# A change to a kernel

A Trainium2 kernel in Tile. Each change is traced through the code before it is run; then its result is given, and at the end why.

## The kernel

This version passes the check below. Parts that the changes do not touch are left out, as marked.

~~~python
from contextlib import ExitStack
import concourse.bass as bass
import concourse.tile as tile
from concourse import mybir
from concourse.masks import make_identity
from concourse._compat import with_exitstack
F32 = mybir.dt.float32
F32R = mybir.dt.float32r
BF16 = mybir.dt.bfloat16
I32 = mybir.dt.int32
U16 = mybir.dt.uint16
F16 = mybir.dt.float16
AF = mybir.ActivationFunctionType
ALU = mybir.AluOpType
AX = mybir.AxisListType
PSUM = bass.MemoryType.PSUM
P = 128
NEG = -(2.0**100)
MASKED = -(2.0**98)
LOWEST = -3.0e38
FAR = 2.0**100
OPEN = 2.0**98
# ... lines 23 to 29 stand in the diff
STEPS_APART = 9
LN_EPS = 1e-5
BN_EPS = 1e-3
@with_exitstack
def gnn_stack(ctx: ExitStack, tc: tile.TileContext, x, adj, k1, b1, g1, be1, k2, b2, g2, be2,
              w1, a1, e0, e1, e2, e3, w3, a3, out):
    nc = tc.nc
    B, N, D = x.shape
    NB = N // P
    C0 = k1.shape[1]
    CB = C0 // P
    HW = 512
    NH = N // HW
    HB = HW // P
    WX = D + 1
    WG = HW // WX
    const = ctx.enter_context(tc.tile_pool(name="const", bufs=1))
# ... lines 47 to 50 left out
    def ps_small(name):
        return ps_big(name)[:, :HW]
    ident = const.tile([P, P], F32, name="ident")
    make_identity(nc, ident)
    ident_h = const.tile([P, P], F16, name="ident_h")
    nc.vector.tensor_copy(ident_h, ident)
    ones = const.tile([P, P], F32, name="ones")
    nc.vector.memset(ones, 1.0)
    mhalf = const.tile([P, NB], F32, name="mhalf")
    nc.vector.memset(mhalf, -0.5)
    bn2 = const.tile([P, 2], F32, name="bn2")
    flag = const.tile([1, 1], I32, name="flag")
# ... lines 63 to 69 stand in the diff
        dst = pool.tile([P, P], F32, name=name)
        nc.vector.tensor_copy(dst, t[:, :P])
        return dst
    def people_weights(sp, tag=""):
        k1_sb = sp.tile([P, C0], F32, name=f"k1_sb{tag}")
        nc.scalar.dma_start(k1_sb, k1)
        k2_sb = sp.tile([P, CB, P], F32, name=f"k2_sb{tag}")
        nc.scalar.dma_start(k2_sb, k2.rearrange("(cb c) o -> c cb o", c=P))
        cols1 = sp.tile([P, 3, CB], F32, name=f"cols1{tag}")
        for n, v in enumerate((b1, g1, be1)):
            nc.scalar.dma_start(cols1[:, n, :], v.rearrange("(cb c) -> c cb", c=P))
        cols2 = sp.tile([P, 3], F32, name=f"cols2{tag}")
# ... lines 82 to 93 stand in the diff
    nc.scalar.dma_start(w3_sb, w3)
    a1_sb = sp.tile([P, 2], F32, name="a1_sb")
    nc.scalar.dma_start(a1_sb, a1.rearrange("(t o) -> o t", o=P))
    a3_sb = sp.tile([P, 2], F32, name="a3_sb")
    nc.scalar.dma_start(a3_sb, a3.rearrange("(t o) u -> o (t u)", o=P))
    edge = const.tile([P, 4], F32, name="edge")
    for n, v in enumerate((e0, e1, e2, e3)):
        nc.scalar.dma_start(edge[:, n : n + 1], v)
    edge_n = const.tile([P, 1], F32, name="edge_n")
    nc.vector.tensor_scalar_mul(edge_n, edge[:, 0:1], -1.0)
    w1t = transposed(sp, w1_sb, "w1t")
    w3t = transposed(sp, w3_sb, "w3t")
    def score_weights(w_in_out, w_out_in, a_sb, name):
# ... lines 107 to 111 left out
        cols = const.tile([P, 1], F32, name=f"{name}_c")
        nc.vector.tensor_copy(cols, t[:, 1:2])
        wide = const.tile([P, P], F32, name=f"{name}_w")
        nc.vector.tensor_scalar_mul(wide, ones, cols)
        ext_p = const.tile([P, WX + 1], F32, name=f"{name}_xp")
# ... lines 117 to 120 left out
        nc.vector.tensor_scalar_mul(wide_p, ones, ext_p[:, P + 1 : P + 2])
        sq = sp.tile([P, P], F32, name=f"{name}_sq")
        nc.vector.tensor_tensor(sq, w_in_out, w_in_out, ALU.mult)
        t = ps_small(f"{name}_norm")
        nc.tensor.matmul(t[:, :P], ones, sq, start=True, stop=True)
        norm = sp.tile([P, 1], F32, name=f"{name}_n")
        nc.vector.tensor_reduce(norm, t[:, :P], AX.X, ALU.max)
# ... lines 128 to 137 stand in the diff
        for n in range(NB):
            nc.vector.bn_stats(st[:, n, :], xs[:, n, :])
# ... lines 140 to 146 stand in the diff
        nc.vector.scalar_tensor_tensor(sh, mv[:, :, 0], -1.0, rstd, ALU.mult, ALU.mult)
        return rstd, sh
    banks.close()
    with tc.tile_pool(name="bank", bufs=2, space=PSUM) as bank, \
            tc.tile_pool(name="pair", bufs=3, space=PSUM) as pair, tc.tile_pool(name="pf", bufs=2) as pf, tc.tile_pool(name="pf_a", bufs=4 * NB) as pf_a, \
            tc.tile_pool(name="pf_t", bufs=2 * NB) as pf_t:
        def rows_of(t):
            return t.rearrange("p (k d) -> p k d", d=D)
        def ps_bank(name, dtype=F32, cols=HW):
            return bank.tile([P, cols], dtype, tag="bank", name=name)
        def in_halves(dst, src, w):
            hi, lo = dst[:, :, :w], dst[:, :, w : 2 * w]
            nc.scalar.activation(hi, src, AF.Copy, scale=1.0 / LEFT)
            nc.vector.scalar_tensor_tensor(lo, hi, -LEFT, src, ALU.mult, ALU.add)
# ... lines 161 to 163 left out
        def bring(b, res):
            res["x"] = pf.tile([P, N], F32, tag="xb", bufs=3, name=f"xb{b}")
            nc.sync.dma_start(rows_of(res["x"]), x[b].rearrange("(k p) d -> p k d", p=P))
            res["a"] = []
            for j in range(NB):
                a = pf_a.tile([P, N], F16, tag="a", name=f"a{b}_{j}")
                nc.gpsimd.dma_start(a, adj[b, j * P : (j + 1) * P, :])
                res["a"].append(a)
        def load(b, res, behind):
            xb = res["x"]
            x3 = rows_of(xb)
            with tc.issue_after(behind) if behind else ExitStack():
                rstd, sh = normed(x3, pf, f"a{b}")
# ... lines 177 to 183 stand in the diff
            res["h"] = hx
        def turned(b, res):
            deg = pf.tile([P, NB], F32, tag="deg", name=f"deg{b}")
            res["at"] = []
            for i in range(NB):
                t = ps_bank(f"at{b}_{i}", F16, N)
                for j in range(NB):
                    nc.tensor.transpose(t[:, j * P : (j + 1) * P],
                                        res["a"][j][:, i * P : (i + 1) * P], ident_h)
                at = pf_t.tile([P, N], F16, tag="at", name=f"att{b}_{i}")
                nc.scalar.activation(at, t, AF.Square, accum_out=deg[:, i : i + 1])
                res["at"].append(at)
                nc.sync.dma_start(at_far[b][i], at)
# ... lines 197 to 202 stand in the diff
                nc.tensor.matmul(acc, left[m][:, n * P : (n + 1) * P], right[:, m, :],
                                 start=(m == 0), stop=(m == NB - 1))
        def first_product(b, res):
            r = pf.tile([P, NB, D], F32, tag="r", name=f"r{b}")
            count = pf.tile([P, NB], F32, tag="count", name=f"count{b}")
            for c in range(0, NB, 2):
                t = pair.tile([P, 2, HW], F32, tag="pair", name=f"racc{b}_{c}")
                for k in range(2):
                    product(t[:, k, : 2 * D + 1], res["a"], c + k, res["h"])
                last = joined(r[:, c : c + 2], t, D)
                nc.vector.tensor_tensor(count[:, c : c + 2], res["deg"][:, c : c + 2], t[:, :, 2 * D],
                                        ALU.subtract)
            res["last"] = last
            many = pf.tile([P, NB], F32, tag="many", name=f"many{b}")
# ... lines 217 to 277 stand in the diff
    t = ps_small("odd_ps")
    nc.tensor.transpose(t[:1, :P], odd_p, ident)
# ... lines 280 to 287 stand in the diff
                nc.gpsimd.tensor_scalar_add(v, var, BN_EPS)
                rs = pn.tile([P, n], F32, name=f"{name}_r")
                nc.gpsimd.tensor_tensor(rs, v, mhalf[:, :n], ALU.pow)
                return rs
            mv1 = pn.tile([P, CB, 2], F32, name="mv1")
            for cb in range(CB):
                nc.vector.bn_aggr(mv1[:, cb, :], st1[:, cb, :, :].rearrange("p n s -> p (n s)"))
            mean1 = pn.tile([P, CB], F32, name="mean1")
            nc.vector.tensor_tensor(mean1, mv1[:, :, 0], cols1[:, 0, :], ALU.add)
            s1 = pn.tile([P, CB], F32, name="s1")
            nc.vector.tensor_tensor(s1, rstd_of(mv1[:, :, 1], CB, "bn1"), cols1[:, 1, :], ALU.mult)
            v1 = pn.tile([P, CB], F32, name="v1")
            nc.vector.tensor_tensor(v1, cols1[:, 0, :], mean1, ALU.subtract)
            nc.vector.tensor_tensor(v1, v1, s1, ALU.mult)
            nc.vector.tensor_tensor(v1, v1, cols1[:, 2, :], ALU.add)
            kc_ps, u_ps = ps_small("kc_ps"), ps_small("u_ps")
            for cb in range(CB):
                k1s = pn.tile([P, P], F32, name=f"k1s{cb}")
# ... lines 306 to 311 left out
            kc = pn.tile([P, P], F32, name="kc")
# ... lines 313 to 316 left out
            for b in range(B):
# ... lines 318 to 325 left out
                people = people_of(b, pnx)
                nc.scalar.copy(people, t)
                done(b, people)
            mv2 = pn.tile([P, 2], F32, name="mv2")
            nc.vector.bn_aggr(mv2, st2.rearrange("p n s -> p (n s)"))
            mean2 = pn.tile([P, 1], F32, name="mean2")
            nc.vector.tensor_tensor(mean2, mv2[:, 0:1], cols2[:, 0:1], ALU.add)
            nc.vector.tensor_tensor(bn2[:, 0:1], rstd_of(mv2[:, 1:2], 1, "bn2"), cols2[:, 1:2], ALU.mult)
            c2 = pn.tile([P, 1], F32, name="c2")
            nc.vector.tensor_tensor(c2, cols2[:, 0:1], mean2, ALU.subtract)
            nc.vector.tensor_tensor(c2, c2, bn2[:, 0:1], ALU.mult)
            nc.vector.tensor_tensor(bn2[:, 1:2], c2, cols2[:, 2:3], ALU.add)
    def general():
        xg = [arm.enter_context(tc.tile_pool(name=f"keep{b}", bufs=1)).tile([P, N], F32, name=f"xg{b}")
              for b in range(B)]
# ... lines 341 to 347 stand in the diff
            for n in range(NB):
                nc.vector.bn_stats(st[:, n, :], xs[:, n, :])
            for n in range(NB):
                nc.vector.bn_aggr(mv[:, n, :], st[:, n, :])
            va = pool.tile([P, NB], F32, tag="ln_va", name=f"va_{tagged}")
            nc.gpsimd.tensor_scalar_add(va, mv[:, :, 1], LN_EPS)
            rstd = pool.tile([P, NB], F32, tag="ln_rs", name=f"rs_{tagged}")
            nc.gpsimd.tensor_tensor(rstd, va, mhalf, ALU.pow)
            sh = pool.tile([P, NB], F32, tag="ln_sh", name=f"sh_{tagged}")
            nc.vector.scalar_tensor_tensor(sh, mv[:, :, 0], -1.0, rstd, ALU.mult, ALU.mult)
            h = pool.tile([P, NB, D], F32, tag="h", bufs=h_bufs, name=f"h_{tagged}")
            for n in range(NB):
                nc.scalar.activation(h[:, n, :], xs[:, n, :], AF.Relu,
                                     bias=sh[:, n : n + 1], scale=rstd[:, n : n + 1])
            return h
        qt = sp.tile([NB, B, P], F32, name="qt")
        with tc.tile_pool(name="pa", bufs=2) as pa, tc.tile_pool(name="pa_rows", bufs=10) as rows:
            def load(b):
                xb = pa.tile([P, NB, D], F32, tag="xb", name=f"xb{b}")
# ... lines 367 to 369 left out
                    a = rows.tile([P, N], I32, tag="adj", name=f"adj{b}_{j}")
# ... lines 371 to 380 left out
            for b in range(B):
# ... lines 382 to 424 left out
                for cb in range(CB):
                    for hf in range(NH):
# ... lines 427 to 429 left out
                        nc.vector.bn_stats(st1[:, cb, b * NH + hf, :], t)
                gacc = ps_big(f"gacc{b}")
                for i in range(NB):
                    for hf in range(NH):
                        nc.tensor.matmul(gacc[:, hf * HW : (hf + 1) * HW], r[:, i, :],
                                         wt[i][:, hf * HW : (hf + 1) * HW],
                                         start=(i == 0), stop=(i == NB - 1))
                nc.scalar.copy(xg[b], gacc)
                t = ps_small(f"qt{b}")
                nc.tensor.transpose(t[:NB, :P], q, ident)
                nc.vector.tensor_copy(qt[:, b, :], t[:NB, :P])
        def spread_q(b, u, pool):
            qx = pool.tile([NB, NB, P], F32, tag="qx", name=f"qx{b}")
# ... lines 443 to 449 stand in the diff
        code_p = arm.enter_context(tc.tile_pool(name="code", bufs=2 * NB))
        def attend(b, layer, values, score, finish):
            sums = pb.tile([P, NB], F32, tag="sums", name=f"sums{b}_{layer}")
            tops = pb.tile([P, NB], F32, tag="tops", name=f"tops{b}_{layer}")
            pts = {}
            def turn(n, p):
                hf, k = divmod(n, HB)
                if k == 0:
                    pts[hf] = pb.tile([P, NB, HW], F32, tag="pt", name=f"pt{b}_{layer}_{hf}")
                t = ps_big(f"ptp{b}_{layer}_{n}")
                for m in range(NB):
                    nc.tensor.transpose(t[:, m * P : (m + 1) * P], p[:, m * P : (m + 1) * P], ident)
                nc.scalar.copy(pts[hf][:, :, k * P : (k + 1) * P], t.rearrange("p (m n) -> p m n", n=P))
            def gather(hf):
                acc = ps_small(f"acc{b}_{layer}_{hf}")
                for m in range(NB):
                    nc.tensor.matmul(acc, values[:, m, :], pts[hf][:, m, :],
                                     start=(m == 0), stop=(m == NB - 1))
                ot = pb.tile([P, HW], F32, tag="ot", name=f"ot{b}_{layer}_{hf}")
                nc.scalar.copy(ot, acc)
                t = ps_small(f"on{b}_{layer}_{hf}")
                for k in range(HB):
                    nc.tensor.transpose(t[:, k * P : (k + 1) * P], ot[:, k * P : (k + 1) * P], ident)
                sl = slice(hf * HB, (hf + 1) * HB)
                rc = pb.tile([P, HB], F32, tag="rc", name=f"rc{b}_{layer}_{hf}")
                nc.vector.reciprocal(rc, sums[:, sl])
                finish(hf, t.rearrange("p (k d) -> p k d", d=D), rc, tops[:, sl])
            last = None
            for n in range(NB + 1):
# ... lines 479 to 485 left out
                last = (n, p)
# ... lines 487 to 505 left out
        def gat(b, layer, xs, codes, weights, masked, finish):
# ... lines 507 to 510 left out
            src = pb.tile([P, NB], F32, tag="src", name=f"src{b}_{layer}")
# ... lines 512 to 528 left out
            dst = pb.tile([P, N], F32, tag="ht", bufs=3, name=f"dst{b}_{layer}")
# ... lines 530 to 541 left out
        def add_people(b):
            xb = rows.tile([P, N], F32, tag="z", bufs=4, name=f"xc{b}")
# ... lines 544 to 550 left out
        def layers(b):
            add_people(b)
            xs = xg[b].rearrange("p (k d) -> p k d", d=D)
# ... lines 554 to 556 left out
                    a = rows.tile([P, N], I32, tag="adj", name=f"ad{b}_{n}")
# ... lines 558 to 571 left out
            def score2(n, top, tagged):
                c = codes(n)
                hk = pb.tile([P, 4, P], F32, tag="hk", name=f"hk{tagged}")
                for k in range(4):
                    nc.scalar.activation(hk[:, k, :], ht[:, n * P : (n + 1) * P], AF.Copy,
                                         scale=edge[:, k : k + 1])
# ... lines 578 to 602 left out
            def finish3(hf, o, rc, top):
# ... lines 604 to 609 left out
                xh = xs[:, hf * HB : (hf + 1) * HB, :]
                nc.vector.scalar_tensor_tensor(m, m, -1.0, xh, ALU.add, ALU.add)
                nc.vector.scalar_tensor_tensor(xh, y, 0.0, m, ALU.max, ALU.add)
                nc.sync.dma_start(
                    out[b, hf * HW : (hf + 1) * HW, :].rearrange("(k p) d -> p k d", p=P), xh)
            yield from gat(b, 3, xs, codes, gat3, ALU.is_le, finish3)
        behind = 6
        running, b = [], 0
        while running or b < B:
            if b < B and len(running) < 2 and (not running or running[0][1] > behind):
                running.append([layers(b), 0])
                b += 1
            for r in list(running):
# ... lines 623 to 650 stand in the diff
    HW = 512
    NH = N // HW
    HB = HW // P
    WX = D + 1
    WS = D + 2
    WG = HW // WS
    with ExitStack() as ctx:
        big = ctx.enter_context(tc.tile_pool(name="big_p", bufs=3, space=PSUM))
        small = ctx.enter_context(tc.tile_pool(name="small_p", bufs=2, space=PSUM))
        pc = ctx.enter_context(tc.tile_pool(name="pc", bufs=2))
        wide_at = pc.tile([1, 2 * B], F32, bufs=1, name="wide_at")
# ... lines 662 to 668 left out
        def ps_small(name):
            return small.tile([P, HW], F32, tag="small", name=name)
# ... lines 671 to 674 left out
        def norm(b, layer, xs, res):
            tg = f"{b}_{layer}"
            st = pc.tile([P, NB, 6], F32, tag="ln_st", bufs=3, name=f"st{tg}")
            mv = pc.tile([P, NB, 2], F32, tag="ln_mv", bufs=3, name=f"mv{tg}")
# ... lines 679 to 682 left out
            va = pc.tile([P, NB], F32, tag="ln_va", name=f"va{tg}")
# ... lines 684 to 690 left out
            for n in range(NB):
                nc.scalar.activation(h[:, n, :], xs[:, n, :], AF.Relu,
                                     bias=sh[:, n : n + 1], scale=rstd[:, n : n + 1])
# ... lines 694 to 701 left out
        def gat(b, layer, xs, weights, finish):
            w, wsrc = weights
            tg = f"{b}_{layer}"
            res = {}
            yield from norm(b, layer, xs, res)
            ht = res["ht"]
            wx = pc.tile([P, NB, WS], F32, tag="wx", name=f"wx{tg}")
# ... lines 709 to 720 left out
            tj = pc.tile([P, NB], F32, tag="tj", name=f"tj{tg}")
# ... lines 722 to 727 left out
            sr = pc.tile([P, N], F32, tag="sr", bufs=2, name=f"sr{tg}")
# ... lines 729 to 745 left out
            uv = pc.tile([P, 2, NB], F32, tag="uv", name=f"uv{tg}")
            nc.scalar.activation(uv[:, 0, :], nt, AF.Exp, bias=top[:, 0:1], scale=-1.0)
            nc.scalar.activation(uv[:, 1, :], nt, AF.Exp, bias=slope_top, scale=-SLOPE)
            nc.vector.tensor_scalar_mul(uv, uv, LEFT * LEFT)
            z = pc.tile([P, NB], F32, tag="z", name=f"z{tg}")
            nc.vector.tensor_scalar(z, s, top[:, 0:1], None, ALU.subtract)
            zl = pc.tile([P, NB], F32, tag="zl", name=f"zl{tg}")
            nc.vector.scalar_tensor_tensor(zl, z, SLOPE, z, ALU.mult, ALU.max)
            row = pc.tile([P, 2, NB], F32, tag="row", name=f"row{tg}")
            nc.vector.tensor_tensor(row[:, 0, :], z, zl, ALU.subtract)
            nc.vector.scalar_tensor_tensor(row[:, 1, :], z, SLOPE, zl, ALU.mult, ALU.subtract)
            nc.scalar.activation(row, row, AF.Exp)
# ... lines 758 to 782 stand in the diff
                nc.vector.scalar_tensor_tensor(px[:, :, WX:], px[:, :, :WX], -LEFT, f, ALU.mult, ALU.add)
                pieces.append(px)
                yield
            def products(hf):
                yy = y_tile(f"yy{tg}_{hf}")[:, : HB * 2 * WX].rearrange("p (k c) -> p k c", c=2 * WX)
                for k in range(HB):
                    i = hf * HB + k
                    t = ps_big(f"av{tg}_{i}").rearrange("p (n c) -> p n c", c=HW)
                    for n in range(2):
                        for j in range(NB):
                            nc.tensor.matmul(t[:, n, : 2 * WX], parts[hf][n][j][:, k * P : (k + 1) * P], pieces[n][:, j, :],
                                             start=(j == 0), stop=(j == NB - 1))
                    nc.scalar.mul(yy[:, k, :], t[:, 0, : 2 * WX], row[:, 0, i : i + 1])
# ... lines 796 to 809 left out
        def attend(b, layer, values, score, finish):
# ... lines 811 to 813 left out
            def turn(n, p):
                hf, k = divmod(n, HB)
                if k == 0:
                    pts[hf] = pc.tile([P, NB, HW], F32, tag="pt", bufs=1, name=f"pt{b}_{layer}_{hf}")
                t = ps_big(f"ptp{b}_{layer}_{n}")
                for m in range(NB):
                    nc.tensor.transpose(t[:, m * P : (m + 1) * P], p[:, m * P : (m + 1) * P], ident)
                nc.scalar.copy(pts[hf][:, :, k * P : (k + 1) * P], t.rearrange("p (m n) -> p m n", n=P))
            def gather(hf):
                acc = ps_small(f"acc{b}_{layer}_{hf}")
                for m in range(NB):
                    nc.tensor.matmul(acc, values[:, m, :], pts[hf][:, m, :],
                                     start=(m == 0), stop=(m == NB - 1))
                ot = pc.tile([P, HW], F32, tag="ot", bufs=2, name=f"ot{b}_{layer}_{hf}")
                nc.scalar.copy(ot, acc)
                t = ps_small(f"on{b}_{layer}_{hf}")
                for k in range(HB):
                    nc.tensor.transpose(t[:, k * P : (k + 1) * P], ot[:, k * P : (k + 1) * P], ident)
                sl = slice(hf * HB, (hf + 1) * HB)
# ... lines 833 to 863 stand in the diff
                for k in range(HB):
                    n = hf * HB + k
                    nc.vector.scalar_tensor_tensor(xs[:, n, :], o[:, k, :D], rc[:, k : k + 1],
                                                   xs[:, n, :], ALU.mult, ALU.add)
            yield from gat(b, 1, xs, gat1, added)
            res = {}
            yield from norm(b, 2, xs, res)
            h, ht = res["h"], res["ht"]
            hk = pc.tile([P, N], F32, tag="ht", bufs=5, name=f"hk{b}")
# ... lines 873 to 882 stand in the diff
                                     ht[:, hf * HW : (hf + 1) * HW], start=True, stop=True)
                y = y_tile(f"z{tagged}")[:, :N]
                nc.vector.tensor_tensor_reduce(y, t, mask, 1.0, HIGHEST, ALU.add, ALU.min, accum_out=low)
                nc.vector.scalar_tensor_tensor(y, y, SLOPE, y, ALU.mult, ALU.min)
                nm = pc.tile([P, 1], F32, tag="nm", bufs=8, name=f"nm{tagged}")
                nc.vector.scalar_tensor_tensor(nm, low, SLOPE, low, ALU.mult, ALU.min)
                return y, nm
            yield from attend(b, 2, h, score2, added)
            def finish3(hf, o, rc):
                y = pc.tile([P, HB, D], F32, tag="ot", bufs=2, name=f"y{b}_{hf}")
                for k in range(HB):
                    nc.vector.tensor_scalar_mul(y[:, k, :], o[:, k, :D], rc[:, k : k + 1])
                m = pc.tile([P, HB, D], F32, tag="ot", bufs=2, name=f"m{b}_{hf}")
                nc.vector.tensor_scalar_min(m, y, 0.0)
                nc.scalar.activation(m, m, AF.Exp)
                xh = xs[:, hf * HB : (hf + 1) * HB, :]
                nc.vector.scalar_tensor_tensor(m, m, -1.0, xh, ALU.add, ALU.add)
                nc.vector.scalar_tensor_tensor(xh, y, 0.0, m, ALU.max, ALU.add)
                nc.sync.dma_start(
                    out[b, hf * HW : (hf + 1) * HW, :].rearrange("(k p) d -> p k d", p=P), xh)
# ... lines 903 to 909 stand in the diff
                r[1] += 1
                if next(r[0], r) is r:
                    running.remove(r)
        wide = pc.tile([1, 1], F32, bufs=1, name="wide")
        nc.vector.tensor_reduce(wide, wide_at, AX.X, ALU.max)
        nc.vector.tensor_copy(flag, wide)
_INS = ['x', 'adj', 'L0_gnn_kernel_1', 'L0_gnn_bias_1', 'L0_gnn_gamma_1', 'L0_gnn_beta_1',
        'L0_gnn_kernel_2', 'L0_gnn_bias_2', 'L0_gnn_gamma_2', 'L0_gnn_beta_2', 'L1_gnn_W', 'L1_gnn_a',
        'L2_gnn_a_0', 'L2_gnn_a_1', 'L2_gnn_a_2', 'L2_gnn_a_3', 'L3_gnn_W', 'L3_gnn_a']
def kernel(**inputs):
# ... lines 920 to 926 left out
    for name in _INS:
        a = _np.ascontiguousarray(inputs[name])
        arrays[f"in_{name}_dram"] = a
        args.append(nc.dram_tensor(f"in_{name}_dram", a.shape, _mybir.dt.from_np(a.dtype), kind="ExternalInput").ap())
    shape = inputs['x'].shape
    args.append(nc.dram_tensor("out_0_dram", shape, _mybir.dt.float32, kind="ExternalOutput").ap())
# ... lines 933 to 936 left out
~~~

## The check

Each version is built for the chip and then run in the instruction-level simulator with its race detector on. The run must end, and the outputs must be finite and agree with the reference within bounds. A version can fail by a data race, a semaphore race, a deadlock, NaN or inf, wrong values, a read of memory that it has not written, or a refusal by the build. The simulator fills memory that was never written with NaN and refuses most reads of bytes that still belong to an earlier tile. Tile gives a tile its slot at its first write; tiles of one tag take their slots in the order in which the code first writes them, while other ready work may be reordered; a deadlock over slots is found when the kernel is built.

## Change 1, to the kernel above

~~~diff
--- before.py
+++ after.py
@@ -23,7 +23,6 @@
 HIGHEST = 3.0e38
 SLOPE = 0.2
 LEFT = 2.0**11
-UP = 2.0**10
 MOST = 31.0
 WIDEST = 10.0
 STREAMS = 4
@@ -63,7 +62,10 @@
     far = ctx.enter_context(tc.tile_pool(name="far", bufs=1, space=bass.MemoryType.DRAM))
     g_far = [far.tile([P, N], F32, name=f"g_far{b}") for b in range(B)]
     at_far = [far.tile([NB, P, N], F16, name=f"at_far{b}") for b in range(B)]
-    people_far = [far.tile([P, N], F32, name=f"people_far{b}") for b in range(B)]
+    plain = ExitStack()
+    kept = plain.enter_context(tc.tile_pool(name="kept", bufs=1))
+    q_keep = kept.tile([P, B, NB], F32, name="q_keep")
+    people = [kept.tile([P, P], F32, name=f"people{n}") for n in range(3)]
     def transposed(pool, src, name):
         t = ps_small(f"{name}_ps")
         nc.tensor.transpose(t[:, :P], src, ident)
@@ -82,12 +84,10 @@
         for n, v in enumerate((b2, g2, be2)):
             nc.scalar.dma_start(cols2[:, n : n + 1], v.rearrange("(c o) -> c o", o=1))
         k1t = [transposed(sp, k1_sb[:, cb * P : (cb + 1) * P], f"k1t{cb}{tag}") for cb in range(CB)]
-        st1 = sp.tile([P, CB, B * NH, 6], F32, name=f"st1{tag}")
-        return k1_sb, k2_sb, k1t, cols1, cols2, st1
+        return k1_sb, k2_sb, k1t, cols1, cols2
     stat = ExitStack()
     sp = stat.enter_context(tc.tile_pool(name="stat", bufs=1))
     first = people_weights(sp)
-    k1_sb, st1 = first[0], first[5]
     w1_sb = sp.tile([P, P], F32, name="w1_sb")
     nc.scalar.dma_start(w1_sb, w1)
     w3_sb = sp.tile([P, P], F32, name="w3_sb")
@@ -128,10 +128,14 @@
         return (ext, wide), (ext_p, wide_p), norm
     gat1, gat1_p, norm1 = score_weights(w1t, w1_sb, a1_sb, "gat1")
     gat3, gat3_p, norm3 = score_weights(w3_sb, w3t, a3_sb, "gat3")
-    q_all = sp.tile([B, N], F32, name="q_all")
-    odd = sp.tile([P, 2 * B * NB + 2], F32, name="odd")
+    odd = sp.tile([P, 3 * B * NB + 2], F32, name="odd")
     for n, norm in enumerate((norm1, norm3)):
-        nc.vector.tensor_scalar(odd[:, 2 * B * NB + n : 2 * B * NB + n + 1], norm, MOST**2 / D, None, ALU.is_gt)
+        nc.vector.tensor_scalar(odd[:, 3 * B * NB + n : 3 * B * NB + n + 1], norm, MOST**2 / D, None, ALU.is_gt)
+    gram_r = sp.tile([P, 2 * D + 2], F32, name="gram_r")
+    gram_g = sp.tile([P, 2 * D + 5], F32, name="gram_g")
+    for t in (gram_r, gram_g):
+        nc.gpsimd.memset(t, 0.0)
+    centre = sp.tile([P, D], F32, name="centre")
     def normed(xs, pool, tagged):
         st = pool.tile([P, NB, 6], F32, tag="ln_st", name=f"st_{tagged}")
         mv = pool.tile([P, NB, 2], F32, tag="ln_mv", name=f"mv_{tagged}")
@@ -140,7 +144,7 @@
         for n in range(NB):
             nc.vector.bn_aggr(mv[:, n, :], st[:, n, :])
         va = pool.tile([P, NB], F32, tag="ln_va", name=f"va_{tagged}")
-        nc.gpsimd.tensor_scalar_add(va, mv[:, :, 1], LN_EPS)
+        nc.gpsimd.tensor_scalar(va, mv[:, :, 1], LN_EPS, LEFT**-2, ALU.add, ALU.mult)
         rstd = pool.tile([P, NB], F32, tag="ln_rs", name=f"rs_{tagged}")
         nc.gpsimd.tensor_tensor(rstd, va, mhalf, ALU.pow)
         sh = pool.tile([P, NB], F32, tag="ln_sh", name=f"sh_{tagged}")
@@ -177,7 +181,14 @@
             for n in range(NB):
                 nc.scalar.activation(x3[:, n, :], x3[:, n, :], AF.Identity, bias=sh[:, n : n + 1],
                                      scale=rstd[:, n : n + 1])
-            nc.vector.tensor_scalar(xb, xb, 0.0, LEFT, ALU.max, ALU.mult)
+            if b == 0:
+                nc.vector.tensor_scalar_max(xb, xb, 0.0)
+                t = ps_bank("centre_ps")
+                for n in range(NB):
+                    nc.tensor.matmul(t[:, :D], ones, x3[:, n, :], start=(n == 0), stop=(n == NB - 1))
+                nc.scalar.activation(centre, t[:, :D], AF.Copy, scale=1.0 / N)
+            nc.vector.scalar_tensor_tensor(x3, x3, 0.0, centre.unsqueeze(1).to_broadcast([P, NB, D]),
+                                           ALU.max, ALU.subtract)
             hx = pf.tile([P, NB, 2 * D + 1], F16, tag="hx", name=f"hx{b}")
             in_halves(hx, x3, D)
             nc.gpsimd.memset(hx[:, :, 2 * D :], 1.0)
@@ -197,6 +208,9 @@
             rdeg = pf.tile([P, NB], F32, tag="rdeg", name=f"rdeg{b}")
             nc.vector.tensor_scalar_max(rdeg, deg, 0.5)
             nc.vector.reciprocal(rdeg, rdeg)
+            nc.vector.tensor_scalar_mul(rdeg, rdeg, LEFT)
+            o = (2 * B + b) * NB
+            nc.vector.tensor_scalar(odd[:, o : o + NB], deg, 0.5, None, ALU.is_lt)
             res["deg"], res["rdeg"] = deg, rdeg
         def product(acc, left, n, right):
             for m in range(NB):
@@ -217,61 +231,72 @@
             nc.vector.tensor_scalar(many, res["deg"], N + 0.5, None, ALU.is_gt)
             nc.vector.scalar_tensor_tensor(odd[:, b * NB : (b + 1) * NB], count, 0.5, many, ALU.is_gt, ALU.max)
             nc.vector.tensor_tensor(r, r, res["rdeg"].unsqueeze(2).to_broadcast([P, NB, D]), ALU.mult)
-            res["r"] = r
-            rd = pf.tile([P, NB], F32, tag="rd", name=f"rd{b}")
-            nc.vector.tensor_scalar_mul(rd, res["rdeg"], LEFT * UP)
             rr = pf.tile([P, NB, WX], F32, tag="rr", bufs=1, name=f"rr{b}")
-            nc.vector.tensor_tensor(rr[:, :, :D], r, rd.unsqueeze(2).to_broadcast([P, NB, D]), ALU.mult)
-            nc.vector.tensor_copy(rr[:, :, D], rd)
+            nc.vector.tensor_tensor(rr[:, :, :D], r, res["rdeg"].unsqueeze(2).to_broadcast([P, NB, D]), ALU.mult)
+            nc.vector.tensor_scalar_mul(rr[:, :, D], res["rdeg"], LEFT)
             rx = pf.tile([P, NB, 2 * WX], F16, tag="rx", name=f"rx{b}")
             in_halves(rx, rr, WX)
             res["rx"] = rx
-        def rows_turned(dst, src, name, scale=1.0):
+            rh = pf.tile([P, NB, 2 * D + 1], F16, tag="rh", name=f"rh{b}")
+            in_halves(rh, r, D)
+            nc.gpsimd.memset(rh[:, :, 2 * D :], 1.0)
+            res["rh"] = rh
+        def sums_of_products(total, xh, own, name):
+            w, d = xh.shape[2], D
+            t = ps_bank(name)
+            for k in range(NB):
+                nc.tensor.matmul(t[:, :w], xh[:, k, :d], xh[:, k, :], start=(k == 0), stop=(k == NB - 1))
+            for k in range(NB):
+                nc.tensor.matmul(t[:, w : w + own], xh[:, k, d : 2 * d], xh[:, k, w - own :],
+                                 start=(k == 0), stop=(k == NB - 1))
+            nc.vector.tensor_tensor(total, total, t[:, : w + own], ALU.add)
+        def rows_turned(dst, src, name, scale):
             for hf in range(NH):
                 t = ps_bank(f"{name}_{hf}")
                 for k in range(HB):
                     nc.tensor.transpose(t[:, k * P : (k + 1) * P], src[:, hf * HB + k, :D], ident)
                 nc.scalar.activation(dst[:, hf * HW : (hf + 1) * HW], t, AF.Copy, scale=scale)
         def second_products(b, res):
-            rs = pf.tile([P, N], F32, tag="rs", name=f"rs{b}")
-            rows_turned(rs, res["r"], f"rn{b}")
             g = pf.tile([P, NB, WX], F32, tag="g", name=f"g{b}")
             for i in range(0, NB, 2):
                 t = pair.tile([P, 2, HW], F32, tag="pair", name=f"gacc{b}_{i}")
                 for k in range(2):
                     product(t[:, k, : 2 * WX], res["at"], i + k, res["rx"])
                 joined(g[:, i : i + 2], t, WX)
-            for cb in range(CB):
-                for hf in range(NH):
-                    t = ps_bank(f"reg{b}_{cb}_{hf}")
-                    nc.tensor.matmul(t, k1_sb[:, cb * P : (cb + 1) * P],
-                                     rs[:, hf * HW : (hf + 1) * HW], start=True, stop=True)
-                    nc.vector.bn_stats(st1[:, cb, b * NH + hf, :], t)
+            sums_of_products(gram_r, res["rh"], 1, f"gram_r{b}")
             o = (B + b) * NB
             nc.vector.tensor_scalar(odd[:, o : o + NB], g[:, :, D], 0.5, None, ALU.is_lt)
+            nc.vector.tensor_scalar_mul(q_keep[:, b, :], g[:, :, D], 1.0 / LEFT)
             gt = pf.tile([P, N], F32, tag="gt", name=f"gt{b}")
-            rows_turned(gt, g, f"gt{b}", 1.0 / UP)
+            rows_turned(gt, g, f"gt{b}", 1.0 / LEFT)
             nc.scalar.dma_start(g_far[b], gt)
-            t = ps_bank(f"qt{b}")
-            nc.tensor.transpose(t[:NB, :P], g[:, :, D], ident)
-            qt = pf.tile([NB, P], F32, tag="qt", name=f"qt{b}")
-            nc.scalar.activation(qt, t[:NB, :P], AF.Copy, scale=1.0 / UP)
-            nc.scalar.dma_start(q_all[b : b + 1, :].rearrange("o (k c) -> o k c", c=P), qt)
+            gh = pf.tile([P, NB, 2 * D + 3], F16, tag="gh", name=f"gh{b}")
+            in_halves(gh, g[:, :, :D], D)
+            nc.vector.tensor_copy(gh[:, :, 2 * D + 1], q_keep[:, b, :])
+            nc.vector.scalar_tensor_tensor(gh[:, :, 2 * D], gh[:, :, 2 * D + 1], -LEFT, g[:, :, D],
+                                           ALU.mult, ALU.add)
+            nc.gpsimd.memset(gh[:, :, 2 * D + 2 :], 1.0)
+            res["gh"] = gh
+        def people_products(b, res):
+            sums_of_products(gram_g, res["gh"], 2, f"gram_g{b}")
         state = [{} for _ in range(B)]
         for b in range(2):
             bring(b, state[b])
         load(0, state[0], None)
-        for b in range(B + 1):
+        for b in range(B + 2):
             if b + 2 < B:
                 bring(b + 2, state[b + 2])
             if b < B:
                 turned(b, state[b])
+            if b > 1:
+                people_products(b - 2, state[b - 2])
+                state[b - 2].clear()
+            if b < B:
                 first_product(b, state[b])
             if b + 1 < B:
                 load(b + 1, state[b + 1], state[b]["last"])
-            if b:
+            if 0 < b <= B:
                 second_products(b - 1, state[b - 1])
-                state[b - 1].clear()
     big[0] = banks.enter_context(tc.tile_pool(name="big", bufs=4, space=PSUM))
     odd_p = sp.tile([P, 1], F32, name="odd_p")
     nc.vector.tensor_reduce(odd_p, odd, AX.X, ALU.max)
@@ -280,8 +305,104 @@
     odd_1 = sp.tile([1, 1], F32, name="odd_1")
     nc.vector.tensor_reduce(odd_1, t[:1, :P], AX.X, ALU.max)
     nc.vector.tensor_copy(flag, odd_1)
-    def second(weights, spread, fetch, people_of, done):
-        k1_sb, k2_sb, k1t, cols1, cols2, st1 = weights
+    def norms():
+        k1_sb, k2_sb, k1t, cols1, cols2 = first
+        rows = float(B * N)
+        with tc.tile_pool(name="pm", bufs=1) as pm:
+            def tile_of(n, name):
+                return pm.tile([P, n], F32, name=name)
+            def products_of(total, name):
+                t = ps_small(f"{name}_ps")
+                nc.tensor.transpose(t[:, :D], total[:, D : 2 * D], ident)
+                c = tile_of(D, name)
+                nc.vector.tensor_tensor(c, t[:, :D], total[:, D : 2 * D], ALU.add)
+                nc.vector.scalar_tensor_tensor(c, c, 1.0 / LEFT, total[:, :D], ALU.mult, ALU.add)
+                return c
+            def joined_sum(total, hi, lo, name):
+                v = tile_of(1, name)
+                nc.vector.scalar_tensor_tensor(v, total[:, lo : lo + 1], 1.0 / LEFT, total[:, hi : hi + 1],
+                                               ALU.mult, ALU.add)
+                return v
+            def scale_of(sq, mean, n, gamma, name):
+                v = tile_of(n, f"{name}_v")
+                nc.vector.tensor_tensor(v, mean, mean, ALU.mult)
+                nc.vector.tensor_tensor(v, sq, v, ALU.subtract)
+                nc.vector.tensor_scalar_max(v, v, 0.0)
+                nc.gpsimd.tensor_scalar_add(v, v, BN_EPS)
+                nc.gpsimd.tensor_tensor(v, v, mhalf[:, :n], ALU.pow)
+                nc.vector.tensor_tensor(v, v, gamma, ALU.mult)
+                return v
+            c_r, c_g = products_of(gram_r, "c_r"), products_of(gram_g, "c_g")
+            m_r = joined_sum(gram_r, 2 * D, 2 * D + 1, "m_r")
+            m_g = joined_sum(gram_g, 2 * D + 2, 2 * D + 4, "m_g")
+            gq = tile_of(1, "gq")
+            nc.vector.tensor_tensor(gq, gram_g[:, 2 * D : 2 * D + 1], gram_g[:, 2 * D + 3 : 2 * D + 4], ALU.add)
+            nc.vector.scalar_tensor_tensor(gq, gq, 1.0 / LEFT, gram_g[:, 2 * D + 1 : 2 * D + 2], ALU.mult, ALU.add)
+            qs = tile_of(2, "qs")
+            sq = tile_of(B * NB, "sq")
+            nc.scalar.activation(sq, q_keep.rearrange("p b n -> p (b n)"), AF.Square, accum_out=qs[:, 1:2])
+            nc.vector.tensor_reduce(qs[:, 0:1], q_keep.rearrange("p b n -> p (b n)"), AX.X, ALU.add)
+            t = ps_small("kr_ps")
+            nc.tensor.matmul(t[:, :C0], c_r, k1_sb, start=True, stop=True)
+            kr = tile_of(C0, "kr")
+            nc.vector.tensor_tensor(kr, t[:, :C0], k1_sb, ALU.mult)
+            t = ps_small("mom_ps")
+            for cb in range(CB):
+                nc.tensor.matmul(t[:, cb : cb + 1], kr[:, cb * P : (cb + 1) * P], ones[:, :1], start=True, stop=True)
+                nc.tensor.matmul(t[:, CB + cb : CB + cb + 1], k1_sb[:, cb * P : (cb + 1) * P], m_r, start=True, stop=True)
+            nc.tensor.matmul(t[:, 2 * CB : 2 * CB + 2], ones, qs, start=True, stop=True)
+            mom = tile_of(2 * CB + 2, "mom")
+            nc.vector.tensor_scalar_mul(mom, t[:, : 2 * CB + 2], 1.0 / rows)
+            s1 = scale_of(mom[:, :CB], mom[:, CB : 2 * CB], CB, cols1[:, 1, :], "s1")
+            mean1 = tile_of(CB, "mean1")
+            nc.vector.tensor_tensor(mean1, mom[:, CB : 2 * CB], cols1[:, 0, :], ALU.add)
+            v1 = tile_of(CB, "v1")
+            nc.vector.tensor_tensor(v1, cols1[:, 0, :], mean1, ALU.subtract)
+            nc.vector.tensor_tensor(v1, v1, s1, ALU.mult)
+            nc.vector.tensor_tensor(v1, v1, cols1[:, 2, :], ALU.add)
+            t, tu = ps_small("kc_ps"), ps_small("u_ps")
+            for cb in range(CB):
+                k1s = tile_of(P, f"k1s{cb}")
+                nc.vector.tensor_scalar_mul(k1s, k1t[cb], s1[:, cb : cb + 1])
+                nc.tensor.matmul(t[:, :P], k1s, k2_sb[:, cb, :], start=(cb == 0), stop=(cb == CB - 1))
+                nc.tensor.matmul(tu[:, :1], k2_sb[:, cb, :], v1[:, cb : cb + 1], start=(cb == 0), stop=(cb == CB - 1))
+            kc = tile_of(P, "kc")
+            nc.vector.tensor_copy(kc, t[:, :P])
+            u = tile_of(1, "u")
+            nc.vector.tensor_copy(u, tu[:, :1])
+            t = ps_small("kg_ps")
+            nc.tensor.matmul(t[:, :P], c_g, kc, start=True, stop=True)
+            kg = tile_of(P, "kg")
+            nc.vector.tensor_tensor(kg, t[:, :P], kc, ALU.mult)
+            t = ps_small("mom2_ps")
+            nc.tensor.matmul(t[:, 0:1], kg, ones[:, :1], start=True, stop=True)
+            nc.tensor.matmul(t[:, 1:2], kc, gq, start=True, stop=True)
+            nc.tensor.matmul(t[:, 2:3], kc, m_g, start=True, stop=True)
+            mom2 = tile_of(3, "mom2")
+            nc.vector.tensor_scalar_mul(mom2, t[:, :3], 1.0 / rows)
+            mean = tile_of(1, "mean")
+            nc.vector.scalar_tensor_tensor(mean, u, mom[:, 2 * CB : 2 * CB + 1], mom2[:, 2:3], ALU.mult, ALU.add)
+            sq2 = tile_of(1, "sq2")
+            nc.vector.tensor_scalar(sq2, u, mom[:, 2 * CB + 1 : 2 * CB + 2], None, ALU.mult)
+            nc.vector.scalar_tensor_tensor(sq2, mom2[:, 1:2], 2.0, sq2, ALU.mult, ALU.add)
+            nc.vector.scalar_tensor_tensor(sq2, sq2, u, mom2[:, 0:1], ALU.mult, ALU.add)
+            cols = tile_of(3, "cols")
+            nc.vector.tensor_copy(cols[:, 0:1], scale_of(sq2, mean, 1, cols2[:, 1:2], "s2"))
+            nc.vector.tensor_tensor(cols[:, 1:2], u, cols[:, 0:1], ALU.mult)
+            mean2 = tile_of(1, "mean2")
+            nc.vector.tensor_tensor(mean2, mean, cols2[:, 0:1], ALU.add)
+            nc.vector.tensor_tensor(mean2, cols2[:, 0:1], mean2, ALU.subtract)
+            nc.vector.scalar_tensor_tensor(cols[:, 2:3], mean2, cols[:, 0:1], cols2[:, 2:3], ALU.mult, ALU.add)
+            diag = pm.tile([P, 3, P], F32, name="diag")
+            for n in range(3):
+                nc.vector.tensor_scalar_mul(diag[:, n, :], ident, cols[:, n : n + 1])
+            t = ps_small("rows_ps")
+            nc.tensor.matmul(t[:, : 3 * P], ones, diag.rearrange("p n c -> p (n c)"), start=True, stop=True)
+            nc.vector.tensor_tensor(people[0], kc, t[:, :P], ALU.mult)
+            for n in range(1, 3):
+                nc.vector.tensor_copy(people[n], t[:, n * P : (n + 1) * P])
+    def second(weights, st1, spread, fetch, people_of, done):
+        k1_sb, k2_sb, k1t, cols1, cols2 = weights
         with tc.tile_pool(name="pn", bufs=1) as pn, tc.tile_pool(name="pn_x", bufs=3) as pnx:
             def rstd_of(var, n, name):
                 v = pn.tile([P, n], F32, name=f"{name}_v")
@@ -341,7 +462,8 @@
         stat = ExitStack()
         sp = stat.enter_context(tc.tile_pool(name="stat_g", bufs=1))
         weights = people_weights(sp, "_g")
-        k1_sb, st1 = weights[0], weights[5]
+        k1_sb = weights[0]
+        st1 = sp.tile([P, CB, B * NH, 6], F32, name="st1")
         def norm_relu(xs, pool, tagged, h_bufs=2):
             st = pool.tile([P, NB, 6], F32, tag="ln_st", name=f"st_{tagged}")
             mv = pool.tile([P, NB, 2], F32, tag="ln_mv", name=f"mv_{tagged}")
@@ -443,7 +565,7 @@
             nc.vector.tensor_tensor(qx, qt[:, b : b + 1, :].to_broadcast([NB, NB, P]),
                                     ident[:NB, :NB].unsqueeze(2).to_broadcast([NB, NB, P]), ALU.mult)
             return u[:NB, :], lambda hf: qx[:, hf * HB : (hf + 1) * HB, :].rearrange("q n p -> q (n p)")
-        second(weights, spread_q, lambda b, pool: xg[b], lambda b, pool: xg[b], lambda b, people: None)
+        second(weights, st1, spread_q, lambda b, pool: xg[b], lambda b, pool: xg[b], lambda b, people: None)
         stat.close()
         pb = arm.enter_context(tc.tile_pool(name="pb", bufs=2))
         rows = arm.enter_context(tc.tile_pool(name="pb_rows", bufs=2))
@@ -623,28 +745,17 @@
                 r[1] += 1
                 if next(r[0], r) is r:
                     running.remove(r)
-    def spread_pair(b, u, pool):
-        ub = pool.tile([B, P], F32, tag="ub", name=f"ub{b}")
-        nc.vector.tensor_scalar_mul(ub, u[:B], ident[:B, b : b + 1])
-        return ub, lambda hf: q_all[:, hf * HW : (hf + 1) * HW]
-    def fetch(b, pool):
-        g = pool.tile([P, N], F32, tag="g", name=f"gf{b}")
-        nc.sync.dma_start(g, g_far[b])
-        return g
-    def people_of(b, pool):
-        return pool.tile([P, N], F32, tag="people", name=f"people{b}")
-    def done(b, people):
-        nc.scalar.dma_start(people_far[b], people)
-    second(first, spread_pair, fetch, people_of, done)
+    norms()
     stat.close()
     banks.close()
     with tc.If(nc.values_load(flag[:1, :1], min_val=0, max_val=1) == 0):
-        plain_layers(tc, people_far, at_far, x, adj, out, ident, mhalf, bn2, edge_n, gat1_p, gat3_p, flag)
+        plain_layers(tc, g_far, q_keep, people, at_far, x, adj, out, ident, mhalf, edge_n, gat1_p, gat3_p, flag)
+    plain.close()
     with tc.If(nc.values_load(flag[:1, :1], min_val=0, max_val=1) == 1):
         with ExitStack() as arm:
             big[0] = arm.enter_context(tc.tile_pool(name="big_g", bufs=4, space=PSUM))
             general()
-def plain_layers(tc, people_far, at_far, x, adj, out, ident, mhalf, bn2, edge_n, gat1, gat3, flag):
+def plain_layers(tc, g_far, q_keep, people, at_far, x, adj, out, ident, mhalf, edge_n, gat1, gat3, flag):
     nc = tc.nc
     B, N, D = x.shape
     NB = N // P
@@ -758,25 +869,30 @@
             yield
             def split(hf):
                 cols = slice(hf * HW, (hf + 1) * HW)
-                for j in range(NB):
-                    down = pc.tile([P, HW], F16, tag=f"down{b % STREAMS}", bufs=NB, name=f"down{tg}_{hf}_{j}")
-                    nc.sync.dma_start(down, at_far[b][j][:, cols])
-                    sign = pc.tile([P, HW], U16, tag=f"up{b % STREAMS}", bufs=NB, name=f"up{tg}_{hf}_{j}")
-                    nc.scalar.activation(sign, sr[:, cols], AF.Sign, bias=tj[:, j : j + 1])
+                for j in range(0, NB, 2):
+                    down = pc.tile([P, 2, HW], F16, tag=f"down{b % STREAMS}", bufs=NB // 2, name=f"down{tg}_{hf}_{j}")
+                    nc.sync.dma_start(down, at_far[b][j : j + 2, :, cols].rearrange("k p i -> p k i"))
+                    sign = pc.tile([P, 2, HW], U16, tag=f"up{b % STREAMS}", bufs=NB // 2, name=f"up{tg}_{hf}_{j}")
+                    for k in range(2):
+                        nc.scalar.activation(sign[:, k, :], sr[:, cols], AF.Sign, bias=tj[:, j + k : j + k + 1])
                     up = sign.bitcast(F16)
                     nc.vector.tensor_tensor(up, sign, down, ALU.mult)
                     nc.vector.tensor_tensor(down, down, up, ALU.subtract)
-                    parts[hf][0].append(up)
-                    parts[hf][1].append(down)
-                    if j % 2:
-                        yield
+                    for k in range(2):
+                        parts[hf][0].append(up[:, k, :])
+                        parts[hf][1].append(down[:, k, :])
+                    yield
             parts = [[[], []] for _ in range(NH)]
             yield from split(0)
             pieces = []
             for n in range(2):
                 f = y_tile(f"f{tg}_{n}")[:, : NB * WX].rearrange("p (k c) -> p k c", c=WX)
-                for k in range(NB):
-                    nc.scalar.mul(f[:, k, :D], wx[:, k, :D], uv[:, n, k : k + 1])
+                if 2 > n:
+                    for k in range(NB):
+                        nc.scalar.mul(f[:, k, :D], wx[:, k, :D], uv[:, n, k : k + 1])
+                else:
+                    nc.vector.tensor_tensor(f[:, :, :D], wx[:, :, :D],
+                                            uv[:, n, :].unsqueeze(2).to_broadcast([P, NB, D]), ALU.mult)
                 nc.vector.tensor_copy(f[:, :, D], uv[:, n, :])
                 px = pc.tile([P, NB, 2 * WX], F16, tag="px", bufs=4, name=f"px{tg}_{n}")
                 nc.scalar.activation(px[:, :, :WX], f, AF.Copy, scale=1.0 / LEFT)
@@ -833,31 +949,34 @@
                 rc = pc.tile([P, HB], F32, tag="rc", name=f"rc{b}_{layer}_{hf}")
                 nc.vector.reciprocal(rc, sums[:, sl])
                 finish(hf, rows_of(t), rc)
-            last = None
-            for n in range(NB + 1):
+            ready = []
+            for n in range(NB + 2):
                 if n < NB:
                     y, low = score(n, lows[:, n : n + 1], f"{b}_{layer}_{n}")
                     nc.scalar.activation(y, y, AF.Exp, bias=low, scale=-1.0,
                                          accum_out=sums[:, n : n + 1])
-                if n > 1 and (n - 1) % HB == 0:
-                    gather((n - 1) // HB - 1)
-                if last is not None:
-                    turn(*last)
-                last = (n, y)
+                    ready.append((n, y))
+                if n >= 2:
+                    turn(*ready.pop(0))
+                    if (n - 2) % HB == HB - 1 and n < NB + 2 - 1:
+                        gather((n - 2) // HB)
                 yield
             gather(NH - 1)
             yield
         def layers(b):
+            kc, u, c = people
             xg = pc.tile([P, N], F32, tag="xg", bufs=STREAMS, name=f"xg{b}")
             xs = rows_of(xg)
             nc.sync.dma_start(xs, x[b].rearrange("(k p) d -> p k d", p=P))
-            pp = pc.tile([P, N], F32, tag="pp", bufs=1, name=f"pp{b}")
-            nc.sync.dma_start(pp, people_far[b])
-            nc.vector.tensor_scalar(pp, pp, bn2[:, 0:1], bn2[:, 1:2], ALU.mult, ALU.add)
+            gt = pc.tile([P, N], F32, tag="gt", bufs=1, name=f"gt{b}")
+            nc.sync.dma_start(gt, g_far[b])
+            for n in range(NB):
+                nc.vector.scalar_tensor_tensor(xs[:, n, :], u, q_keep[:, b, n : n + 1], xs[:, n, :], ALU.mult, ALU.add)
+            nc.gpsimd.tensor_tensor(xs, xs, c.unsqueeze(1).to_broadcast([P, NB, D]), ALU.add)
             yield
             t = ps_big(f"x1_{b}")
             for n in range(NB):
-                nc.tensor.transpose(t[:, n * P : (n + 1) * P], pp[:, n * P : (n + 1) * P], ident)
+                nc.tensor.matmul(t[:, n * P : (n + 1) * P], gt[:, n * P : (n + 1) * P], kc, start=True, stop=True)
             nc.vector.tensor_tensor(xg, t, xg, ALU.add)
             yield
             def added(hf, o, rc):
@@ -873,10 +992,9 @@
             nc.vector.tensor_scalar_mul(hk, ht, edge_n)
             yield
             def score2(n, low, tagged):
-                a = pc.tile([P, N], BF16, tag="adj", bufs=2, name=f"ad{tagged}")
-                nc.gpsimd.dma_start(a, adj[b, n * P : (n + 1) * P, :])
-                mask = pc.tile([P, N], BF16, tag="mask", bufs=3, name=f"mask{tagged}")
-                nc.vector.tensor_scalar(mask, a, 0.0, FAR, ALU.is_equal, ALU.mult)
+                mask = pc.tile([P, N], BF16, tag="mask", bufs=4, name=f"mask{tagged}")
+                nc.gpsimd.dma_start(mask, adj[b, n * P : (n + 1) * P, :])
+                nc.vector.tensor_scalar(mask, mask, 0.0, FAR, ALU.is_equal, ALU.mult)
                 t = ps_big(f"ek{tagged}")
                 for hf in range(NH):
                     nc.tensor.matmul(t[:, hf * HW : (hf + 1) * HW], hk[:, n * P : (n + 1) * P],
@@ -903,7 +1021,7 @@
             yield from gat(b, 3, xs, gat3, finish3)
         running, b = [], 0
         while running or b < B:
-            if b < B and len(running) < STREAMS and (not running or running[-1][1] > STEPS_APART):
+            if b < B and len(running) < STREAMS and (not running or running[-1][1] > 9):
                 running.append([layers(b), 0])
                 b += 1
             for r in list(running):
~~~

### Trace

1. Hunks in order.
   - `UP` goes.
   - `people_far` becomes pool `kept` (`q_keep`, `people[0..2]`).
   - `st1` leaves `people_weights`.
   - `odd` grows to 3·B·NB+2; `gram_r`, `gram_g` and `centre` appear.
   - `normed` scales its variance by `LEFT**-2`.
   - `load` subtracts `centre`.
   - `turned` scales `rdeg` and adds an `odd` column block.
   - `first_product` adds `rh`. `second_products` adds `gh` and the `gram_r` sums, `people_products` the `gram_g` sums. The loop runs B+2 trips.
   - `norms()` replaces the plain call of `second`, and `general` passes its own `st1`.
   - In `plain_layers`, `split` works in pairs, `f` gains a dead branch, `attend` delays `turn` by two, `layers` uses `gt`, `mask` is made in place, and 9 replaces a constant.

2. Scales. `va = (var+eps)·2^-22`, and pow -0.5 gives 2048/sqrt(var+eps), so `sh` and x3 carry LEFT. The old line multiplied by LEFT after the max, so `in_halves` still gets LEFT·h. `GpSimd` reads and writes only SBUF here. `rdeg` is LEFT/deg, hence r = LEFT·r_true. `rr` is LEFT²·r_true/deg and its column D is LEFT²/deg. The fp16 high half is LEFT/deg, at most 2048 for deg ≥ 1, far from overflow. g then carries LEFT where it carried UP, and `rows_turned(..., 1.0 / LEFT)` and `q_keep` undo exactly that. The lines of `joined` are left out, but its old uses returned the scale of the high half.

3. Centre. For b = 0, eight matmuls with `ones` sum x3 over rows into one bank tile (512 B used), start at n=0 and stop at n=7. ACT writes `centre` with scale 1/N, before the first DVE read. Does subtracting it alter the answer? For deg > 0 the normalised rows sum to 1, so r shifts by a constant, and that constant cancels in `cols1[:,0] - mean1`. Rows of deg 0 would break this, but the new `odd` block flags `deg < 0.5` and sends the run to `general`. All batches use the same centre.

4. `odd` writes: columns b·NB, (B+b)·NB, (2B+b)·NB and the last two. Every column is written before `tensor_reduce(odd_p, odd...)`.

5. Gram sums. For `rh`, w=257, own=1: columns 0..256, then 257; total 258 = 2D+2. For `gh`, w=259, own=2: total 261 = 2D+5, or 1044 B, inside one bank. The second group has start=True in the same bank after the first has ended. The Trainium skill's PSUM page says such a start clears the has_written bits of the bank, not its data, so finished columns keep their values. Columns of `gram_g`: 2D is hi·q_lo, 2D+1 is hi·q_hi, 2D+2 is sum hi, 2D+3 is lo·q_hi, 2D+4 is sum lo. `gq` and the `joined_sum` call for `m_g` pick exactly these. Both grams are memset before the first add.

6. Are all `gh` columns written? `in_halves` writes 0..255, `tensor_copy` writes 257, the next line writes 256 reading 257, and memset writes 258. `rh` gets 0..255 and 256. Complete.

7. Slots and trips. Trip 0: turned(0), first_product(0), load(1). Trip 1: turned(1), first_product(1), load(2), second_products(0). Trip 2: people_products(0) precedes second_products(1). `rh(b+2)` is written at trip b+2, after `rh(b)` was read at trip b+1, so two buffers suffice, and `gh(b)` is read before `gh(b+1)` exists. Trip B: second_products(B-1), and people_products(B-2). Trip B+1: only people_products(B-1). Clearing of state comes after the last use.

8. Space in that phase: `rh` and `gh` add about 16.5 KB, while `rs`, `qt`, `q_all` and `st1` give back about 13 KB or more. With N=1024, the visible pf tiles make about 74 KB and pf_a plus pf_t 96 KB. Const and stat add some 15 KB, well below 208 KiB.

9. `norms`. `kr = (C·k1)*k1` summed with ones gives E[x²]·rows. m_r gives the mean. `scale_of` forms sq-mean², clamps, adds eps and takes pow on SBUF. Single-shot matmuls into separate columns keep each other's data. The two interleaved groups `t` and `tu` are separate `ps_big` slots, hence separate banks. `mean = u·E[q] + kc·m_g`, and sq2 = (u·E[q²] + 2·kc·gq)·u + kg: the expansion of (kc·g+u·q)². `diag` is 3·128 = 384 columns, which `ones` turns into row broadcasts. `people[0]` takes one PSUM operand. Does cancellation spoil it? Centring makes the mean square small and only lo·lo, about 2^-22, is dropped. This stays a mild numeric risk.

10. Pool nesting: `kept` opens before `stat`; `stat.close()`, then the first If, then `plain.close()`. Last opened closes first. `general` still has `bn2`, `qt`, its own `st1`, and does not read `people`. Its call to `second` has the new argument order.

11. `layers`: xs[:, n, :] += u·q for node n·128+p, then c is added on GpSimd from SBUF. `gt` block n as lhsT with kc gives [node, o], as the old transpose gave. `gt` bufs=1: written in step 1, read in step 2; another stream starts ten steps later.

12. `split`: tiles are [P,2,512], bufs NB//2 = 4, so the bytes per tag equal 8 of [P,512]. Pair j=0 reads at_far rows 0..1; j=6 reads 6..7. `up[:, k, :]` keeps list order 0..7. There were four yields and there are four now.

13. `attend`, n=0..9. n=0,1 only score. n=2 turns 0. n=5 turns 3 and gathers 0; n=6 starts `pt` for half 1, after gather(0) read half 0, with bufs=1. n=9 turns 7, and the condition n<9 blocks a double gather; gather(1) follows. The list empties. Does a neighbour need `pt` meanwhile? It starts ten steps later, so its n=2 falls after this stream's last gather.

14. `y` now has y_{n-2}, y_{n-1}, y_n live until turn(n-2), three instead of two. The count of buffers in `y_tile` is left out. After each step two remain, leaving one more for another stream's short-lived `f` if there are three slots. No printed line shows fewer. `h` likewise lives one step longer, with its count left out.

15. `mask` in place: the cast DMA from GpSimd writes BF16, DVE rewrites it, the reduction reads it in the same score. `2 > n` is always true for n in 0,1, so `f` is unchanged. 9 equals `STEPS_APART`.

16. Forecast: no printed line yields a fault. The riskiest new access is the third live `y` in `attend`, closed as far as shown by `turn(*ready.pop(0))` coming before the yield. Next is the sq-mean² cancellation, eased by `centre`. A pass is expected, with a slot deadlock as the main alternative.

Verdict before the run: it passes the check (chance of passing: 72 in 100).

### Result

The version passed the check.

## Why change 1 passed

A near version produced NaN or inf:

~~~text
NonfiniteError: rx0_522 has 5743 nonfinite elements, 4.347595687984496%
~~~

From that version to this one:

~~~diff
--- before.py
+++ after.py
@@ -233,8 +233,6 @@
             nc.vector.tensor_tensor(r, r, res["rdeg"].unsqueeze(2).to_broadcast([P, NB, D]), ALU.mult)
             rr = pf.tile([P, NB, WX], F32, tag="rr", bufs=1, name=f"rr{b}")
-            rd = pf.tile([P, NB], F32, tag="rd", name=f"rd{b}")
-            nc.vector.tensor_scalar_mul(rd, res["rdeg"], LEFT)
-            nc.vector.tensor_tensor(rr[:, :, :D], r, rd.unsqueeze(2).to_broadcast([P, NB, D]), ALU.mult)
-            nc.vector.tensor_scalar_mul(rr[:, :, D], rd, LEFT)
+            nc.vector.tensor_tensor(rr[:, :, :D], r, res["rdeg"].unsqueeze(2).to_broadcast([P, NB, D]), ALU.mult)
+            nc.vector.tensor_scalar_mul(rr[:, :, D], res["rdeg"], LEFT)
             rx = pf.tile([P, NB, 2 * WX], F16, tag="rx", name=f"rx{b}")
             in_halves(rx, rr, WX)
~~~

The tightest place is the fp16 split of `rr` into `rx`. `turned` now runs `nc.vector.tensor_scalar_mul(rdeg, rdeg, LEFT)`, so `rdeg` is LEFT/deg and `r` is LEFT times the true mean. This version multiplies once more by `res["rdeg"]`, giving LEFT²·r/deg, and column D by `LEFT`, giving LEFT²/deg. `in_halves` divides by LEFT: the high halves are 2048·r/deg and 2048/deg, and the clamp at 0.5 holds the latter to 4096.

The near version put `rd`, LEFT times `rdeg`, in both places. Its `rr` held LEFT³·r/deg and LEFT³/deg, and the high halves 4194304·r/deg and 4194304/deg. The fp16 maximum is 65504, so column D overflows for deg below about 64, and the others where |r|/deg exceeds about 0.0156. The message names `rx0_522`, the tile of that split for b = 0. Its count and percentage give 132096 elements, which is 128·8·129: one half of `rx` if NB is 8. That the high half was flagged is likely, since the shape is not printed. The rule is the fp16 range, general arithmetic borne out by the message; the scales come from the code.

On a chip. No chip run of this version is shown, and a pass in the simulator leaves that open.

The trace in hindsight. The forecast was right. Step 2 decided it: it followed LEFT through `rdeg`, `r` and `rr` and bounded the column D high half by 2048 for deg ≥ 1; deg 0 gives 4096, also finite. It did not bound the other columns. 

Recounted: 258 and 261 Gram columns, 1044 B; 16512 B for `rh` and `gh`; ten `attend` trips with `turn` at n = 2 to 9 and `gather(0)` at n = 5.

Step 14 rested on the left-out buffer count of `y_tile` and guessed at three; the pass settles that no slot deadlock arises, as well as the lifetime of `h`. Steps 3 and 8 took N as 1024, which is not printed. The cancellation doubt of step 9 is settled for the inputs run only.

To carry over. When a change moves a power-of-two scale into a shared factor such as `rdeg`, recompute the exponent at each product that uses it, up to the fp16 write, and compare that value with 65504 at the smallest degree.
